# A change to a kernel

A Trainium2 kernel in Tile for eight cores. Each change is traced through the code before it is run; then its result is given, and at the end why.

## The inputs

From the reference program:

~~~python
kernel_name = 'mk_adaln_d1_jaxref_r4_3e8f2e'
~~~

The reference program's inputs, by name, type and shape, before any split over the cores:

~~~text
L0_attn_x: bfloat16 [4, 512, 512]
L0_attn_Wxproj: bfloat16 [257, 512]
L0_attn_Winproj: bfloat16 [128, 512]
L0_attn_Woutproj: bfloat16 [512, 128]
L0_attn_conv_w: bfloat16 [512, 1, 4]
L0_attn_conv_b: bfloat16 [512]
L0_attn_A_log: bfloat16 [128]
L0_attn_D: bfloat16 [512]
L0_ffn_w_router: bfloat16 [2, 512]
L0_ffn_w_fc: bfloat16 [2, 2048, 512]
L0_ffn_w_proj: bfloat16 [2, 512, 2048]
L0_c: bfloat16 [4, 512]
L0_wmod: bfloat16 [512, 3072]
~~~

## The kernel

This version passes the check below.

~~~python
import numpy as np
import concourse.bass as bass
import concourse.tile as tile
from concourse import mybir
from concourse.kernels.custom_comms.mesh import tile_mesh_alltoall_device
from concourse.libnrt import PhysicalAddress, get_dma_mask_from_physical
F32 = mybir.dt.float32
BF16 = mybir.dt.bfloat16
F16 = mybir.dt.float16
I32 = mybir.dt.int32
AF = mybir.ActivationFunctionType
ALU = mybir.AluOpType
ET = mybir.EngineType
L, D, S, H = 512, 512, 128, 2048
T = 256
DT = D // 128
HT = H // 128
BLK = 32
NS = 256 + BLK
XB = 128 - BLK
EPS = 1e-5
HM_SCALE = 1.0 / 64
PIECES = ((0, 1, 0, 256), (1, 2, 0, 256), (0, 1, 256, 512), (1, 2, 256, 512))
def input_shard_spec():
    b = ("core_a", "core_b")
    return {"L0_attn_x": (b, None, None), "L0_wmod": (None, b + ("hbm",))}
def kernel(tc, ins, outs):
    nc = tc.nc
    out = outs[0]
    g = lambda n: ins["L0_" + n]
    x, cvec, wmod = g("attn_x"), g("c"), g("wmod")
    Wx, Win, Wout = g("attn_Wxproj"), g("attn_Winproj"), g("attn_Woutproj")
    conv_w, conv_b, A_log, Dv = g("attn_conv_w"), g("attn_conv_b"), g("attn_A_log"), g("attn_D")
    w_r, w_fc, w_pj = g("ffn_w_router"), g("ffn_w_fc"), g("ffn_w_proj")
    V, A, G, P, SP = nc.vector, nc.scalar, nc.gpsimd, nc.tensor, nc.sync
    with (
        tc.sbuf_pool(name="sb", bufs=1) as sb,
        tc.sbuf_pool(name="wk", bufs=3) as wk,
        tc.psum_pool(name="ps", bufs=8) as ps,
    ):
        def psum(shape, dt=F32, name="ps"):
            return ps.tile(shape, dt, tag="bank", name=name)
        def st(shape, dt, name):
            return sb.tile(shape, dt, name=name)
        res = [st([128, j1 - j0, hi - lo], BF16, f"res{i}") for i, (j0, j1, lo, hi) in enumerate(PIECES)]
        every = [st([128, 8, j1 - j0, hi - lo], BF16, f"every{i}") for i, (j0, j1, lo, hi) in enumerate(PIECES)]
        with tc.manual_schedule(), nc.allow_non_contiguous_dma(reason="tiny vectors"):
            A.preload_act_table_set("natural_log_exp_and_others")
            ct = st([16, 128], BF16, "ct")
            SP.dma_start(out=ct[:], in_=cvec.rearrange("b (k p) -> (b k) p", p=128))
            cw = st([128, DT, 4], BF16, "cw")
            G.dma_start(out=cw[:], in_=conv_w[:, 0, :].rearrange("(k p) t -> p k t", p=128))
            wsh = st([128, DT, 384], BF16, "wsh")
            A.dma_start(out=wsh[:], in_=wmod.rearrange("(k p) n -> p k n", p=128))
            pid = SP.partition_id()
            half = pid % 2
            xq = st([3, D], BF16, "xq")
            SP.dma_start(out=xq[:], in_=x[0][bass.ds(half * (T - 3), 3), :])
            xo = st([128, 2, D], BF16, "xo")
            SP.dma_start(out=xo[:], in_=x[0].rearrange("(n p) d -> p n d", p=128)[:, bass.ds(half * 2, 2), :])
            winn = st([128, D], BF16, "winn")
            SP.dma_start(out=winn[:], in_=Win[:, :])
            wo = st([128, DT, S], BF16, "wo")
            SP.dma_start(out=wo[:], in_=Wout.rearrange("(k p) s -> p k s", p=128))
            rows = [st([n, 128], BF16, f"rows{n}") for n in (12, 9)]
            ROWS = ((0, 0, 4, Wx[2 * S].rearrange("(k p) -> k p", p=128)),
                    (0, 4, 12, w_r.rearrange("e (k p) -> (e k) p", p=128)),
                    (1, 0, 4, conv_b.rearrange("(k p) -> k p", p=128)),
                    (1, 4, 8, Dv.rearrange("(k p) -> k p", p=128)),
                    (1, 8, 9, A_log.rearrange("(o p) -> o p", o=1)))
            vecs = [st([128, n], F32, f"vecs{n}") for n in (12, 9)]
            wd, wrc = vecs[0][:, 0:4], vecs[0][:, 4:12].rearrange("p (e k) -> p e k", e=2)
            cbf, dv, al = vecs[1][:, 0:4], vecs[1][:, 4:8], vecs[1][:, 8:9]
            def row_load(i):
                t, lo, hi, src = ROWS[i]
                SP.dma_start(out=rows[t][lo:hi, :], in_=src)
            def to_vecs(t):
                n = rows[t].shape[0]
                pt = psum([128, 12], BF16, "pvec")
                P.transpose(pt[:, 0:n], rows[t][:], idb[0:n, 0:n])
                return lambda: V.tensor_copy(vecs[t][:], pt[:, 0:n])
            row_load(0)
            row_load(1)
            wfn = st([128, 4, D], BF16, "wfn")
            SP.dma_start(out=wfn[:], in_=w_fc[0, 0:512, :].rearrange("(n p) d -> p n d", p=128))
            tb = np.zeros((8, 128, 9), np.float32)
            for r in range(8):
                tb[r, :, 8] = r % 2
                if r % 2 == 0:
                    tb[r, :, r + 1] = 1
            tbl = nc.inline_tensor(tb)
            who = st([128, 1, 9], F32, "who")
            SP.dma_start(out=who[:], in_=tbl[bass.ds(pid, 1), :, :].rearrange("a p o -> p a o"))
            flag = who[:, 0, 8:9]
            for i in range(2, 5):
                row_load(i)
            wfT = st([128, 2, DT, H], BF16, "wfT")
            wpT = [st([128, 2, HT, 256], BF16, f"wpT{c}") for c in range(2)]
            wxT = st([128, DT, 2 * S], BF16, "wxT")
            winT = st([128, DT, S], BF16, "winT")
            def wf_load(e, lo, hi):
                SP.dma_start_transpose(out=wfT[:, e, :, lo:hi], in_=w_fc[e, lo:hi, :])
            def wpc(e, ht, lo, hi):
                return wpT[lo // 256][:, e, ht, lo % 256:(hi - 1) % 256 + 1]
            def wp_load(e, lo, hi):
                SP.dma_start_transpose(out=wpT[lo // 256][:, e, :, lo % 256:(hi - 1) % 256 + 1], in_=w_pj[e, lo:hi, :])
            silu_e = st([16, 128], F32, "silu_e")
            A.activation(silu_e[:], ct[:], AF.Exp, scale=-1.0)
            A.activation(silu_e[:], silu_e[:], AF.Ln, bias=1.0)
            A.activation(silu_e[:], silu_e[:], AF.Exp, scale=-1.0)
            warm = st([128, 512], BF16, "warm")
            V.memset(warm[:], 0.25)
            iota = st([128, 2, NS], F16, "iota")
            for j in range(2):
                for c0, c1, s0 in ((0, 128, 0), (128, 256, 128 + BLK), (256, NS, 128)):
                    G.iota(iota[:, j, c0:c1], pattern=[[1, c1 - c0]], base=s0 - 128 * j,
                           channel_multiplier=-1, allow_small_or_imprecise_dtypes=True)
            tok = st([128, 2], F32, "tok")
            G.iota(tok[:], pattern=[[128, 2]], base=0, channel_multiplier=1, allow_small_or_imprecise_dtypes=True)
            nst = st([128, 2], F32, "nst")
            G.iota(nst[:], pattern=[[-128, 2]], base=NS, channel_multiplier=-1, allow_small_or_imprecise_dtypes=True)
            ones_h = st([128, 128], F16, "ones_h")
            G.memset(ones_h[:], 1.0)
            eps_t = st([128, 1], F32, "eps_t")
            G.memset(eps_t[:], EPS)
            ones_f = st([128, 128], F32, "ones_f")
            G.memset(ones_f[:], 1.0)
            mones = st([128, 128], F16, "mones")
            G.memset(mones[:], -1.0)
            zero = st([128, T], F32, "zero")
            G.memset(zero[:], 0.0)
            perm = st([128, 2, 384], BF16, "perm")
            G.memset(perm[:, :, NS:], 0.0)
            yt = [st([128, 2, 128], BF16, f"yt{c}") for c in range(2)]
            for c in range(2):
                G.memset(yt[c][:, :, BLK:], 0.0)
            R = st([128, DT, 4], F16, "R")
            G.memset(R[:, :, 2], 1.0)
            G.memset(R[:, :, 3], 0.0)
            id16 = st([128, 128], F16, "id16")
            V.tensor_scalar(id16[:], iota[:, 0, 0:128], 0.0, None, ALU.is_equal)
            idb = st([128, 128], BF16, "idb")
            V.tensor_copy(idb[:], id16[:])
            po = [psum([128, D], F32, f"po{j}") for j in range(2)]
            small = psum([128, 32], F32, "small")
            warm_b = psum([128, 512], F32, "warm_b")
            def warmup(n, pt=warm_b):
                for i in range(n):
                    P.matmul(pt[:], warm[:, 0:128], warm[:], start=True, stop=True, skip_group_check=True)
            warmup(7)
            sc = st([128, 4, DT], F16, "sc")
            scr = st([16, 128], F16, "scr")
            msend = st([128, 8, 3], F32, "msend")
            mod = st([128, 8, 3], F32, "mod")
            modc = mod[:].rearrange("p r m -> p (r m)")
            sa_, ca_, ga_, sb_, cb_, gb_ = [modc[:, 4 * i:4 * i + 4] for i in range(6)]
            dk = [st([128, 4, 128], F16, f"dk{d}") for d in range(DT)]
            def taps(d, eng=V, ks=range(4)):
                for k in ks:
                    eng.tensor_scalar(dk[d][:, k, :], id16[:], cwf[:, d, k:k + 1], None, ALU.mult)
            cwf = st([128, DT, 4], F32, "cwf")
            A.copy(cwf[:], cw[:])
            def taps_a(d, ks):
                for k in ks:
                    A.activation(dk[d][:, k, :], id16[:], AF.Copy, scale=cwf[:, d, k:k + 1])
            taps_a(0, range(4))
            taps_a(2, (0, 1))
            tri = st([128, 2, 128], F16, "tri")
            trc = st([128, 128], F16, "trc")
            V.tensor_scalar(trc[:], iota[:, 0, 0:128], 0.0, -1.0, ALU.is_ge, ALU.mult)
            def tri_j(j):
                V.tensor_scalar(tri[:, j, :], id16[:], nst[:, j:j + 1], None, ALU.mult)
                V.tensor_add(tri[:, j, :], tri[:, j, :], trc[:])
            tri_j(0)
            V.tensor_mul(scr[:], silu_e[:], ct[:])
            pt16 = psum([128, 16], F16, "tpc")
            P.transpose(pt16[:], scr[:], id16[0:16, 0:16])
            tri_j(1)
            st6 = st([128, 3, 6], F32, "st6")
            mvq = st([3, 2], F32, "mvq")
            V.bn_stats(st6[0:3, 2, :], xq[:])
            V.tensor_copy(sc[:].rearrange("p b k -> p (b k)"), pt16[:])
            V.bn_aggr(mvq[:], st6[0:3, 2, :])
            warmup(1)
            pm = psum([128, 3, 4], F32, "pm")
            for m in range(3):
                for k in range(DT):
                    P.matmul(pm[:, m, :], wsh[:, k, m * 128:(m + 1) * 128], sc[:, :, k], start=k == 0, stop=k == DT - 1)
            xT = st([128, DT, T], BF16, "xT")
            ptx = psum([128, DT, T], BF16, "ptx")
            for d in range(DT):
                for j in range(2):
                    P.transpose(ptx[:, d, j * 128:(j + 1) * 128], xo[:, j, d * 128:(d + 1) * 128], idb[:])
            vec0 = to_vecs(0)
            pwin = psum([128, DT, S], BF16, "pwin")
            for d in range(DT):
                P.transpose(pwin[:, d, :], winn[:, d * 128:(d + 1) * 128], idb[:])
            for j in range(2):
                P.matmul(po[j][:], idb[:], xo[:, j, :], start=True, stop=False, skip_group_check=True)
            warmup(1)
            V.bn_stats(st6[:, 0, :], xo[:, 0, :])
            for h in range(2):
                V.tensor_copy(msend[:, h::2, :], pm[:].rearrange("p m b -> p b m"))
            tile_mesh_alltoall_device(tc, mod[:], msend[:], replica_groups=[list(range(8))])
            SP.dma_start_transpose(out=wxT[:], in_=Wx[0:2 * S, :])
            wf_load(0, 512, 1536)
            n16 = st([128, 2, D], F16, "n16")
            nq = st([3, D], F16, "nq")
            mv1 = st([128, 2, 2], F32, "mv1")
            rs1 = st([128, 2], F32, "rs1")
            rsq = st([3, 1], F32, "rsq")
            V.bn_aggr(mv1[:, 0, :], st6[:, 0, :])
            V.bn_stats(st6[:, 1, :], xo[:, 1, :])
            V.bn_aggr(mv1[:, 1, :], st6[:, 1, :])
            vec0()
            def rstd(o, var, n=128):
                A.activation(o, var, AF.Ln, bias=eps_t[0:n, :])
                A.activation(o, o, AF.Exp, scale=-0.5)
            rstd(rs1[:, 0:1], mv1[:, 0, 1:2])
            rstd(rsq[:], mvq[:, 1:2], 3)
            rstd(rs1[:, 1:2], mv1[:, 1, 1:2])
            A.copy(winT[:], pwin[:])
            taps_a(2, (2, 3))
            V.tensor_scalar(n16[:, 0, :], xo[:, 0, :], mv1[:, 0, 0:1], rs1[:, 0:1], ALU.subtract, ALU.mult)
            V.tensor_scalar(nq[:], xq[:], mvq[:, 0:1], rsq[:], ALU.subtract, ALU.mult)
            ca1 = st([128, 4], F32, "ca1")
            V.tensor_scalar(ca1[:], ca_, 1.0, None, ALU.add)
            V.tensor_scalar(n16[:, 1, :], xo[:, 1, :], mv1[:, 1, 0:1], rs1[:, 1:2], ALU.subtract, ALU.mult)
            taps(3, G, (0, 1))
            wdr = st([128, DT, 128], BF16, "wdr")
            G.tensor_copy(wdr[:], wd.unsqueeze(2).to_broadcast([128, DT, 128]))
            taps(3, G, (2, 3))
            ptt = [psum([128, 2, T], F16, f"tp{i}") for i in range(2)]
            for j in range(2):
                for d in range(DT):
                    P.transpose(ptt[d % 2][:, d // 2, j * 128:(j + 1) * 128], n16[:, j, d * 128:(d + 1) * 128], id16[:])
            ptq = psum([128, DT, 4], F16, "tpq")
            for d in range(DT):
                P.transpose(ptq[:, d, 0:3], nq[:, d * 128:(d + 1) * 128], id16[0:3, 0:3])
            caf = st([128, 4], F32, "caf")
            V.tensor_scalar(caf[:], ca_, 1.0, flag, ALU.add, ALU.mult)
            saf = st([128, 4], F32, "saf")
            V.tensor_scalar(saf[:], sa_, flag, None, ALU.mult)
            hTa = st([128, DT, T + 4], F16, "hT")
            for d in range(DT):
                o, i = hTa[:, d, 3:3 + T], ptt[d % 2][:, d // 2, :]
                if d % 2 == 0:
                    V.tensor_scalar(o, i, ca1[:, d:d + 1], sa_[:, d:d + 1], ALU.mult, ALU.add)
                else:
                    A.activation(o, i, AF.Identity, scale=ca1[:, d:d + 1], bias=sa_[:, d:d + 1])
            taps_a(1, (0,))
            A.copy(xT[:, 0:2, :], ptx[:, 0:2, :])
            hq = st([128, DT, 3], F32, "hq")
            V.tensor_mul(hq[:], ptq[:, :, 0:3], caf[:].unsqueeze(2).to_broadcast([128, DT, 3]))
            V.tensor_add(hTa[:, :, 0:3], hq[:], saf[:].unsqueeze(2).to_broadcast([128, DT, 3]))
            wdc = st([128, DT], F32, "wdc")
            G.tensor_sub(wdc[:], wrc[:, 1, :], wrc[:, 0, :])
            sb1 = st([128, 8], F32, "sb1")
            G.tensor_copy(sb1[:, 0:4], sb_)
            G.tensor_scalar(sb1[:, 4:8], cb_, 1.0, None, ALU.add)
            wrj = st([128, 2, DT], F32, "wrj")
            G.tensor_mul(wrj[:, 0, :], sb1[:, 4:8], wdc[:])
            G.tensor_mul(wrj[:, 1, :], sb1[:, 0:4], wdc[:])
            taps(1, G, (1,))
            gsrc = modc.rearrange("p (x y) -> p x y", y=12)[:, :, 8:12]
            g2 = st([128, 2, 4], F32, "g2")
            gab = st([128, 2, 4], F32, "gab")
            gtmp = st([128, 2, 4], F32, "gtmp")
            V.tensor_scalar(g2[:], gsrc, 2.0, None, ALU.mult)
            V.tensor_scalar(gab[:], gsrc, 0.0, 0.5, ALU.is_ge, ALU.subtract)
            V.scalar_tensor_tensor(gtmp[:], g2[:], -1.0, g2[:], ALU.mult, ALU.max)
            V.scalar_tensor_tensor(gab[:], gtmp[:], 0.5, gab[:], ALU.max, ALU.mult)
            ga, gcl = gab[:, 0, :], gab[:, 1, :]
            sp_ = st([128, 2], F32, "sp_")
            V.tensor_reduce(sp_[:], wrj[:], mybir.AxisListType.X, ALU.add)
            to_vecs(1)()
            taps(1, V, (2, 3))
            gas = st([128, DT], F32, "gas")
            G.tensor_scalar(gas[:], ga, 1.0 / HM_SCALE, None, ALU.mult)
            dg = st([128, DT], F32, "dg")
            G.tensor_mul(dg[:], ga, dv)
            wog = st([128, DT, S], F16, "wog")
            def wog_d(eng, d):
                eng.tensor_scalar(wog[:, d, :], wo[:, d, :], gas[:, d:d + 1], None, ALU.mult)
            wog_d(G, 0)
            wog_d(G, 1)
            xc = [st([128, T], F16, f"xc{d}") for d in range(DT)]
            pd = psum([128, T], F32, "pd")
            def conv(d, mid=None):
                pt = psum([128, T], F32, "conv")
                for k in (3, 0, 1, 2):
                    P.matmul(pt[:], dk[d][:, k, :], hTa[:, d, k:k + T], start=k == 3, stop=k == 2)
                if mid:
                    mid()
                if d == 3:
                    A.activation(xc[d][:], pt[:], AF.Identity, bias=cbf[:, d:d + 1])
                else:
                    V.tensor_scalar(xc[d][:], pt[:], cbf[:, d:d + 1], None, ALU.add)
            def proj(pt, w, i):
                for d in (0, 2, 3, 1):
                    P.matmul(pt[:], w[:, d, :], i(d), start=d == 0, stop=d == 1)
            own = lambda d: hTa[:, d, 3:T + 3]
            delta = st([128, T], F32, "delta")
            dA = st([128, T], F32, "dA")
            def step(ds):
                for d in ds:
                    P.matmul(pd[:], wdr[:, d, :], hTa[:, d, 3:T + 3], start=d == 0, stop=d == 3)
            step((0, 2, 1))
            conv(0, lambda: step((3,)))
            u = st([128, T], F32, "u")
            A.activation(u[:], pd[:], AF.Abs)
            A.activation(u[:], u[:], AF.Exp, scale=-1.0)
            A.activation(u[:], u[:], AF.Ln, bias=1.0)
            pS = small[:, 0:2]
            P.matmul(pS, ones_f[:], sp_[:], start=True, stop=True, skip_group_check=True)
            S01 = st([128, 2], F32, "S01")
            V.tensor_copy(S01[:], pS)
            S0m = st([128, 1], F32, "S0m")
            V.tensor_scalar(S0m[:], S01[:, 0:1], -1.0 / D, None, ALU.mult)
            a_neg = st([128, 1], F32, "a_neg")
            A.activation(a_neg[:], al, AF.Exp)
            S0n = st([128, 4], F32, "S0n")
            A.activation(S0n[:, 2:3], S01[:, 1:2], AF.Abs)
            conv(2)
            wrp = st([128, DT], F32, "wrp")
            G.tensor_scalar(wrp[:], wrj[:, 0, :], S0m[:], None, ALU.add)
            G.tensor_copy(R[:, :, 0], wrp[:])
            G.tensor_sub(R[:, :, 1], wrp[:], R[:, :, 0])
            RD32 = st([128, DT, 2], F32, "RD32")
            RD = st([128, DT, 4], F16, "RD")
            G.tensor_mul(RD32[:, :, 0], wrp[:], dg[:])
            G.tensor_copy(RD32[:, :, 1], dg[:])
            G.tensor_copy(RD[:, :, 0::2], RD32[:])
            G.tensor_sub(RD[:, :, 1::2], RD32[:], RD[:, :, 0::2])
            V.scalar_tensor_tensor(delta[:], pd[:], 0.0, u[:], ALU.max, ALU.add)
            conv(3)
            wpn = st([128, H], BF16, "wpn")
            A.dma_start(out=wpn[:, 0:H // 2], in_=w_pj[0, 0:128, 0:H // 2])
            A.dma_start(out=wpn[:, H // 2:], in_=w_pj[0, 0:128, H // 2:])
            A.copy(xT[:, 2:4, :], ptx[:, 2:4, :])
            conv(1)
            V.tensor_scalar(a_neg[:], a_neg[:], -1.0, None, ALU.mult)
            wog_d(V, 2)
            wog_d(V, 3)
            A.activation(dA[:], delta[:], AF.Exp, scale=a_neg[:])
            dD = st([128, DT, 128], F16, "dD")
            for d in range(2):
                G.tensor_scalar(dD[:, d, :], id16[:], dg[:, d:d + 1], None, ALU.mult)
            bup = st([128, T], F32, "bup")
            bu = st([128, T], F32, "bu")
            hs = st([128, T], F32, "hs")
            pB = psum([128, T], F32, "pB")
            proj(pB, wxT[:, :, 0:S], own)
            V.tensor_mul(bup[:], delta[:], pB[:])
            px = psum([128, T], F32, "px")
            proj(px, winT[:], lambda d: xc[d][:])
            V.tensor_mul(bu[:], px[:], bup[:])
            V.tensor_tensor_scan(hs[:], dA[:], bu[:], 0.0, ALU.mult, ALU.add)
            hsend = st([128, 8, 1], F32, "hsend")
            hrecv = st([128, 8, 1], F32, "hrecv")
            V.tensor_scalar(hsend[:, :, 0], who[:, 0, 0:8], hs[:, T - 1:T], None, ALU.mult)
            tile_mesh_alltoall_device(tc, hrecv[:], hsend[:], replica_groups=[list(range(8))])
            wf_load(0, 1536, 2048)
            wf_load(1, 0, 1024)
            wf_load(1, 1024, 2048)
            for p in ((0, 128, 256), (1, 0, 256), (0, 256, 512), (1, 256, 384), (1, 384, 512)):
                wp_load(*p)
            pC = psum([128, T], F32, "pC")
            proj(pC, wxT[:, :, S:2 * S], own)
            cs = st([128, T], F32, "cs")
            A.activation(cs[:], pC[:], AF.Copy, scale=HM_SCALE)
            for d in range(2, DT):
                A.activation(dD[:, d, :], id16[:], AF.Copy, scale=dg[:, d:d + 1])
            gb_rep = st([128, DT, 128], F16, "gb_rep")
            G.tensor_copy(gb_rep[:], gcl.unsqueeze(2).to_broadcast([128, DT, 128]))
            G.tensor_mul(S0n[:, 0:1], S01[:, 1:2], S0n[:, 2:3])
            G.tensor_copy(S0n[:, 1:2], S0n[:, 0:1])
            G.tensor_scalar(S0n[:, 3:4], S0n[:, 0:1], -1.0 / D, None, ALU.mult)
            pv = small[:, 4:8]
            for d in range(DT):
                P.matmul(pv, wog[:, d, :], R[:, d, :], start=d == 0, stop=d == DT - 1, skip_group_check=True)
            v0 = st([128, 4], F32, "v0")
            A.copy(v0[:], pv)
            def wf_group(d):
                pt = psum([128, 512], BF16, "tpwf")
                for n in range(4):
                    P.transpose(pt[:, n * 128:(n + 1) * 128], wfn[:, n, d * 128:(d + 1) * 128], idb[:])
                return lambda: A.copy(wfT[:, 0, d, 0:512], pt[:])
            def wp_group(i):
                pt = psum([128, 8, 128], BF16, "tpwp")
                for n in range(8):
                    P.transpose(pt[:, n, :], wpn[:, (i * 8 + n) * 128:(i * 8 + n + 1) * 128], idb[:])
                return pt, wpT[0][:, 0, i * 8:i * 8 + 8, 0:128]
            pw = psum([128, D], F16, "tpw")
            for d in range(DT):
                P.transpose(pw[:, d * 128:(d + 1) * 128], wog[:, d, :], id16[:])
            woT = st([128, D], F16, "woT")
            A.copy(woT[:], pw[:])
            wf_group(0)()
            wf_group(1)()
            qa = small[:, 8:16].rearrange("p (j q) -> p j q", j=2)
            qm = small[:, 16:20].rearrange("p (j q) -> p j q", j=2)
            for j in range(2):
                for d in range(DT):
                    P.matmul(qa[:, j, :], xT[:, d, j * 128:(j + 1) * 128], R[:, d, :], start=d + j == 0, stop=False,
                             skip_group_check=True)
                for d in range(DT):
                    P.matmul(qa[:, j, :], xc[d][:, j * 128:(j + 1) * 128], RD[:, d, :], start=False, stop=d == DT - 1,
                             skip_group_check=True)
            qc = st([128, 2, 4], F32, "qc")
            q0 = st([128, 2, 2], F32, "q0")
            qs = st([128, 2, 2], F32, "qs")
            wf_group(2)()
            for j in range(2):
                for d in range(DT):
                    P.matmul(po[j][:, d * 128:(d + 1) * 128], xc[d][:, j * 128:(j + 1) * 128], dD[:, d, :],
                             start=False, stop=False, skip_group_check=True)
            wf_group(3)()
            gbr = st([128, D], F32, "gbr")
            prow = psum([128, 512], F32, "row_gb")
            for d in range(DT):
                P.matmul(prow[:, d * 128:(d + 1) * 128], gb_rep[:, d, :], id16[:], start=True, stop=True, skip_group_check=True)
            A.copy(gbr[:], prow[:])
            v32 = st([128, 2], F32, "v32")
            V.tensor_add(v32[:], v0[:, 0::2], v0[:, 1::2])
            cum = st([128, T], F32, "cum")
            V.tensor_tensor_scan(cum[:], dA[:], zero[:], 1.0, ALU.mult, ALU.add)
            vv = st([128, 4], F16, "vv")
            V.tensor_copy(vv[:, 0::2], v32[:])
            V.tensor_copy(qc[:], qa)
            h0 = st([128, 1], F32, "h0")
            V.tensor_reduce(h0[:], hrecv[:, :, 0], mybir.AxisListType.X, ALU.add)
            V.tensor_sub(vv[:, 1::2], v32[:], vv[:, 0::2])
            V.tensor_add(q0[:], qc[:, :, 0::2], qc[:, :, 1::2])
            hm = st([128, T], F16, "hm")
            hf = st([128, T], F32, "hf")
            for j in range(2):
                js = slice(j * 128, (j + 1) * 128)
                V.scalar_tensor_tensor(hf[:, js], cum[:, js], h0[:], hs[:, js], ALU.mult, ALU.add)
            for j in range(2):
                js = slice(j * 128, (j + 1) * 128)
                V.tensor_mul(hm[:, js], hf[:, js], cs[:, js])
            warm_c = psum([128, 512], F32, "warm_c")
            def po_hm(j):
                P.matmul(po[j][:], hm[:, j * 128:(j + 1) * 128], woT[:], start=False, stop=True, skip_group_check=True)
            po_hm(0)
            for j in range(2):
                for k in range(2):
                    P.matmul(qm[:, j, :], hm[:, j * 128:(j + 1) * 128], vv[:, k::2], start=j + k == 0, stop=k == 1,
                             skip_group_check=True)
            po_hm(1)
            warmup(1, warm_c)
            wpa = wp_group(0)
            wpb = wp_group(1)
            junk = st([128, D], F32, "junk")
            ssq = st([128, 2], F32, "ssq")
            sm = st([128, 2], F32, "sm")
            za = st([128, 2], F32, "za")
            zz = st([128, 2], F32, "zz")
            n2 = [st([128, D], BF16, f"n2{j}") for j in range(2)]
            zq = qs[:, :, 0]
            for j in range(2):
                A.activation(junk[:], po[j][:], AF.Square, accum_out=ssq[:, j:j + 1])
            V.tensor_add(qs[:], qm, q0[:])
            V.tensor_scalar(sm[:], qs[:, :, 1], -1.0 / D, None, ALU.mult)
            V.scalar_tensor_tensor(za[:], zq, -1.0, zq, ALU.mult, ALU.max)
            em = st([128, 2], F32, "em")
            V.tensor_mul(em[:], sm[:], sm[:])
            V.tensor_mul(zz[:], za[:], zq)
            V.tensor_scalar(em[:], em[:], -1.0, EPS, ALU.mult, ALU.add)
            V.tensor_scalar(n2[0][:, 0:256], po[0][:, 0:256], sm[:, 0:1], None, ALU.add)
            V.scalar_tensor_tensor(zz[:], em[:], S0n[:, 1:2], zz[:], ALU.mult, ALU.add)
            e1 = st([128, 2], F16, "e1")
            V.scalar_tensor_tensor(e1[:], ssq[:], S0n[:, 3:4], zz[:], ALU.mult, ALU.is_lt)
            rsb = st([128, 2], BF16, "rsb")
            rsf = st([128, 2], F32, "rsf")
            rs2 = st([128, 2], F32, "rs2")
            for j in range(2):
                A.activation(rs2[:, j:j + 1], ssq[:, j:j + 1], AF.Ln, bias=em[:, j:j + 1], scale=1.0 / D)
            A.activation(rs2[:], rs2[:], AF.Exp, scale=-0.5)
            V.tensor_scalar(n2[0][:, 256:], po[0][:, 256:], sm[:, 0:1], None, ALU.add)
            A.activation(n2[1][:], po[1][:], AF.Identity, bias=sm[:, 1:2])
            pr = small[:, 20:23]
            P.matmul(pr[:, 0:1], tri[:, 0, :], e1[:, 0:1], start=True, stop=True, skip_group_check=True)
            P.matmul(pr[:, 1:2], mones[:], e1[:, 0:1], start=True, stop=False, skip_group_check=True)
            P.matmul(pr[:, 1:2], tri[:, 1, :], e1[:, 1:2], start=False, stop=True, skip_group_check=True)
            P.matmul(pr[:, 2:3], ones_h[:], e1[:, 0:1], start=True, stop=False, skip_group_check=True)
            P.matmul(pr[:, 2:3], ones_h[:], e1[:, 1:2], start=False, stop=True, skip_group_check=True)
            pos = pr
            for j in range(2):
                V.tensor_scalar(perm[:, j, 0:NS], iota[:, j, :], pos[:, j:j + 1], rs2[:, j:j + 1], ALU.is_equal, ALU.mult)
            eo_i = st([128, 1], I32, "eo_i")
            A.copy(wpa[1], wpa[0][:])
            h2T = st([128, DT, NS], BF16, "h2T")
            permT = st([128, 3, T], BF16, "permT")
            parts = ((0, 128), (128, NS))
            gb = [[psum([128, 2, hi - lo], F32, f"gat{lo}{i}") for i in range(2)] for lo, hi in parts]
            for b, (lo, hi) in enumerate(parts):
                for j in range(2):
                    for d in range(DT):
                        P.matmul(gb[b][d // 2][:, d % 2, :], n2[j][:, d * 128:(d + 1) * 128], perm[:, j, lo:hi],
                                 start=j == 0 and d % 2 == 0, stop=j == 1, skip_group_check=True)
                for d in (0, 2, 1, 3):
                    o, i = h2T[:, d, lo:hi], gb[b][d // 2][:, d % 2, :]
                    if d >= 2:
                        V.tensor_scalar(o, i, sb1[:, 4 + d:5 + d], sb1[:, d:d + 1], ALU.mult, ALU.add)
                    else:
                        A.activation(o, i, AF.Identity, scale=sb1[:, 4 + d:5 + d], bias=sb1[:, d:d + 1])
            A.copy(wpb[1], wpb[0][:])
            V.tensor_scalar(eo_i[:], pos[:, 2:3], 128.5, None, ALU.is_gt)
            posc = st([128, 2], F32, "posc")
            V.tensor_copy(posc[:], pos[:, 0:2])
            nd = st([128, 1], F32, "nd")
            V.tensor_scalar(nd[:], pos[:, 2:3], 128.0, None, ALU.subtract)
            V.tensor_mul(nd[:], nd[:], nd[:])
            ext_i = st([128, 1], I32, "ext_i")
            V.tensor_scalar(ext_i[:], nd[:], BLK * BLK + 0.5, None, ALU.is_gt)
            z = st([128, 2], F32, "z")
            V.tensor_copy(rsb[:], rs2[:])
            V.tensor_copy(rsf[:], rsb[:])
            V.tensor_mul(z[:], zq, rs2[:])
            x1 = st([128, 2, D], F32, "x1")
            A.copy(x1[:, 0, :], po[0][:])
            V.tensor_copy(x1[:, 1, :], po[1][:])
            pw_ = st([128, 2], F32, "pw_")
            A.activation(pw_[:], z[:], AF.Abs, bias=S01[:, 1:2])
            A.activation(pw_[:], pw_[:], AF.Exp, scale=-1.0)
            V.tensor_scalar_add(pw_[:], pw_[:], 1.0)
            V.tensor_mul(pw_[:], pw_[:], rsf[:])
            V.reciprocal(pw_[:], pw_[:])
            COL = ((0, 128), (128, 128), (256, BLK))
            aT = [st([128, HT, w], BF16, f"aT{b}") for b, (_, w) in enumerate(COL)]
            def of_e(a):
                return a.rearrange("p o n -> p (o n)")
            def fc(pt, e, h, w, hts):
                for i, ht in enumerate(hts):
                    for d in range(DT):
                        P.matmul(pt[:, i * w:(i + 1) * w], wfT[:, e, d, ht * 128:(ht + 1) * 128], h(d),
                                 start=d == 0, stop=d == DT - 1)
            pend = []
            def act_end():
                if pend:
                    V.tensor_mul(*pend.pop())
            def act(pt, out):
                n = pt.shape[0]
                hb = wk.tile([128, 512], BF16, name="hb")[0:n, :]
                mx = wk.tile([128, 512], BF16, name="mx")[0:n, :]
                A.copy(hb, pt)
                V.tensor_scalar(mx, hb, 0.25, None, ALU.mult)
                act_end()
                V.tensor_max(mx, mx, hb)
                pend.append((out, mx, hb))
            def chosen(fn):
                with tc.If(eo > 0) as cmp:
                    fn(1)
                with cmp.Else():
                    fn(0)
            def flat(a):
                return a.rearrange("p h t -> p (h t)")
            hcol = lambda b: (lambda d: h2T[:, d, COL[b][0]:COL[b][0] + COL[b][1]])
            for e in range(2):
                for h4 in range(HT // 4):
                    pt = psum([128, 512], F32, "fc")
                    fc(pt, e, hcol(e), 128, range(h4 * 4, h4 * 4 + 4))
                    act(pt[:], flat(aT[e][:, h4 * 4:(h4 + 1) * 4, :]))
                    if e == h4 == 0:
                        ptp3 = psum([128, 3, T], BF16, "tpp")
                        for j in range(2):
                            for b, c0 in enumerate((0, 128, 256)):
                                P.transpose(ptp3[:, b, j * 128:(j + 1) * 128], perm[:, j, c0:c0 + 128], idb[:])
                        A.copy(permT[:], ptp3[:])
            eo = P.value_load(eo_i[0:1, 0:1], min_val=0, max_val=1)
            pts = psum([128, 512], F32, "fc")
            chosen(lambda e: fc(pts, e, hcol(2), BLK, range(HT)))
            act(pts[:], flat(aT[2][:]))
            act_end()
            CS = ((0, 256), (256, 384), (384, 512))
            ys = [[st([128, hi - lo], BF16, f"ys{c}{e}") for e in range(2)] for c, (lo, hi) in enumerate(CS)]
            yo = st([128, D], BF16, "yo")
            def proj_e(c, e, mid=None):
                lo, hi = CS[c]
                pt = psum([128, hi - lo], F32, "pj")
                for ht in range(HT):
                    if mid and ht == HT // 2:
                        mid()
                    P.matmul(pt[:], aT[e][:, ht, :], wpc(e, ht, lo, hi), start=ht == 0, stop=ht == HT - 1)
                V.tensor_mul(ys[c][e][:], pt[:], gbr[:, lo:hi])
            def proj_o(c):
                pt = psum([128, 2, BLK], F32, "pj")
                def part(e):
                    for k in range(2):
                        for ht in range(HT):
                            P.matmul(pt[:, k, :], wpT[c][:, e, ht, k * 128:(k + 1) * 128], aT[2][:, ht, :],
                                     start=ht == 0, stop=ht == HT - 1, skip_group_check=True)
                chosen(part)
                V.tensor_mul(yt[c][:, :, 0:BLK], pt[:], gcl[:, 2 * c:2 * c + 2].unsqueeze(2).to_broadcast([128, 2, BLK]))
                def back():
                    py = psum([128, 256], BF16, "tpo")
                    for k in range(2):
                        P.transpose(py[:, k * 128:(k + 1) * 128], yt[c][:, k, :], idb[:])
                    A.copy(yo[:, c * 256:(c + 1) * 256], py[:])
                return back
            def fin(pts, c, blks, first, last):
                lo, hi = CS[c]
                for j in range(2):
                    for blk in blks:
                        y = yo[:, lo:hi] if blk == 2 else ys[c][blk][:]
                        P.matmul(pts[j][:], permT[:, blk, j * 128:(j + 1) * 128], y, start=blk == first, stop=blk == last)
            def fin_out(pts, c):
                lo, hi = CS[c]
                for j in range(2):
                    r = res[lo // 256 * 2 + j][:, 0, lo % 256:(hi - 1) % 256 + 1]
                    V.scalar_tensor_tensor(r, pts[j][:], pw_[:, j:j + 1], x1[:, j, lo:hi], ALU.mult, ALU.add)
            proj_e(0, 0)
            proj_e(0, 1)
            back = proj_o(0)
            proj_e(1, 0)
            back()
            pb = st([128, 2], F32, "pb")
            aX = st([128, HT, XB], BF16, "aX")
            pTX = st([XB, T], BF16, "pTX")
            yX = st([XB, D], BF16, "yX")
            def corr_x(lo, hi, pt):
                py = pt[0:XB, 0:hi - lo]
                for ht in range(HT):
                    P.matmul(py, aX[:, ht, :], of_e(wpT[lo // 256][:, bass.ds(eo, 1), ht, :]), start=ht == 0,
                             stop=ht == HT - 1)
                V.tensor_mul(yX[:, lo:hi], py, gbr[0:XB, lo:hi])
            def add_x(lo, hi, pts):
                for j in range(2):
                    pt = pts[j][:, 0:hi - lo]
                    P.matmul(pt, pTX[:, j * 128:(j + 1) * 128], yX[:, lo:hi], start=True, stop=True)
                    V.scalar_tensor_tensor(x1[:, j, lo:hi], pt, pb[:, j:j + 1], x1[:, j, lo:hi], ALU.mult, ALU.add)
            ext = nc.values_load(ext_i[0:1, 0:1], engines=[ET.PE, ET.Activation, ET.DVE], min_val=0, max_val=1)
            with tc.If(ext > 0):
                xs = st([128, 2], F32, "xs")
                xa = st([128, 2], F32, "xa")
                xe = st([128, 2], F32, "xe")
                bad = st([128, 2], F32, "bad")
                V.tensor_add(xa[:], posc[:], tok[:])
                V.tensor_scalar(xs[:], xa[:], -2.0, NS - 1.0, ALU.mult, ALU.add)
                V.tensor_copy(xe[:], e1[:])
                V.tensor_mul(xs[:], xs[:], xe[:])
                V.tensor_add(xs[:], xs[:], xa[:])
                V.tensor_scalar(xs[:], xs[:], 128.0 + BLK, None, ALU.subtract)
                V.tensor_scalar(bad[:], xs[:], 0.0, None, ALU.is_ge)
                V.tensor_scalar(xs[:], xs[:], tok[:, 0:1], None, ALU.subtract)
                permX = st([128, 2, XB], BF16, "permX")
                for j in range(2):
                    V.tensor_scalar(permX[:, j, :], iota[:, 0, 0:XB], xs[:, j:j + 1], rsf[:, j:j + 1], ALU.is_equal, ALU.mult)
                hX = st([128, DT, XB], BF16, "hX")
                ptg_x = psum([128, 512], F32, "gatX")
                for d in range(DT):
                    pt = ptg_x[:, d * XB:(d + 1) * XB]
                    for j in range(2):
                        P.matmul(pt, n2[j][:, d * 128:(d + 1) * 128], permX[:, j, :], start=j == 0, stop=j == 1)
                    V.tensor_scalar(hX[:, d, :], pt, sb1[:, 4 + d:5 + d], sb1[:, d:d + 1], ALU.mult, ALU.add)
                aXt = st([XB, H], BF16, "aXt")
                ptf_x = [psum([128, 512], F32, "fcX") for _ in range(2)]
                ptp = psum([128, 1024], BF16, "tpX")
                for i in range(4):
                    pt = ptf_x[i % 2][0:XB, :]
                    for d in range(DT):
                        P.matmul(pt, hX[:, d, :], of_e(wfT[:, bass.ds(eo, 1), d, i * 512:(i + 1) * 512]), start=d == 0,
                                 stop=d == DT - 1)
                    act(pt, aXt[:, i * 512:(i + 1) * 512])
                    act_end()
                for i in range(2):
                    for ht in range(8):
                        P.transpose(ptp[:, ht * XB:(ht + 1) * XB], aXt[:, (i * 8 + ht) * 128:(i * 8 + ht + 1) * 128],
                                    idb[0:XB, 0:XB])
                    V.tensor_copy(flat(aX[:, i * 8:(i + 1) * 8, :]), ptp[:, 0:8 * XB])
                for j in range(2):
                    P.transpose(ptp[0:XB, j * 128:(j + 1) * 128], permX[:, j, :], idb[:])
                V.tensor_copy(pTX[:], ptp[0:XB, 0:T])
                corr_x(0, 256, ptf_x[0])
                V.tensor_mul(pb[:], pw_[:], bad[:])
                add_x(0, 256, (ptf_x[1], ptg_x))
                V.tensor_sub(pw_[:], pw_[:], pb[:])
            f0 = [psum([128, 256], F32, "fin") for j in range(2)]
            fin(f0, 0, (0, 1, 2), 0, 2)
            fin_out(f0, 0)
            proj_e(2, 0)
            proj_e(1, 1)
            with tc.If(ext > 0):
                ptx2 = [psum([128, 256], F32, "finX") for j in range(2)]
                corr_x(256, 512, ptx2[0])
                add_x(256, 512, (ptx2[1], ptx2[0]))
            back = proj_o(1)
            f1 = [psum([128, 128], F32, "fin") for j in range(2)]
            f2 = [psum([128, 128], F32, "fin") for j in range(2)]
            proj_e(2, 1, back)
            fin(f1, 1, (0, 1, 2), 0, 2)
            fin_out(f1, 1)
            fin(f2, 2, (0, 2), 0, 1)
            fin(f2, 2, (1,), 0, 1)
            fin_out(f2, 2)
        outv = out.rearrange("b (h j p) d -> p (b h) j d", h=2, j=2)
        with tc.collective(replica_groups=[list(range(8))], shared_outs=[e[:] for e in every], sems=len(PIECES)) as cc:
            recv = list(cc.sems)
            for arm in tc.SwitchCoreId([ET.Pool, ET.SP], n=128):
                rank = arm.logical % 8
                if rank == 0:
                    tot = 0
                    for r in range(1, 8):
                        tot += bin(_mask(arm, r, 0)).count("1")
                    cc.wait_entry_barrier(synchronizes=[e[:] for e in every])
                    for i, (j0, j1, lo, hi) in enumerate(PIECES):
                        nc.gpsimd.dma_start(out=outv[:, 0, j0:j1, lo:hi], in_=res[i][:])
                        cc.wait_inc(recv[i], tot, acquire=[every[i][:]])
                        nc.sync.dma_start(out=outv[:, 1:8, j0:j1, lo:hi], in_=every[i][:, 1:8])
                else:
                    pa = _core(arm, 0)
                    for i in range(len(PIECES)):
                        cc.remote_dma(every[i][:, rank], res[i][:], remote_sem=recv[i], pid=pa.pnc, routing_id=pa.rid,
                                      dma_engine_mask=_mask(arm, rank, 0))
def _core(arm, r):
    from concourse.libnrt import logical_to_physical_core_id
    lg = arm.logical - arm.logical % 8 + r
    return PhysicalAddress.from_phys(logical_to_physical_core_id(lg), node_id=arm.pa.node_id)
def _mask(arm, src, dst):
    return get_dma_mask_from_physical(_core(arm, src).phys, _core(arm, dst).phys)
~~~

## The check

Each version is built for the chip and then run in the instruction-level simulator with its race detector on. The run must end, and the outputs must be finite and agree with the reference within bounds. A version can fail by a data race, a semaphore race, a deadlock, NaN or inf, wrong values, a read of memory that it has not written, or a refusal by the build. The simulator fills memory that was never written with NaN and refuses most reads of bytes that still belong to an earlier tile. Tile gives a tile its slot at its first write; tiles of one tag take their slots in the order in which the code first writes them, while other ready work may be reordered; a deadlock over slots is found when the kernel is built.

## Change 1, to the kernel above

~~~diff
--- before.py
+++ after.py
@@ -62,27 +62,20 @@
             SP.dma_start(out=winn[:], in_=Win[:, :])
             wo = st([128, DT, S], BF16, "wo")
             SP.dma_start(out=wo[:], in_=Wout.rearrange("(k p) s -> p k s", p=128))
-            rows = [st([n, 128], BF16, f"rows{n}") for n in (12, 9)]
+            rows = [st([n, 128], BF16, f"rows{n}") for n in (16, 5)]
             ROWS = ((0, 0, 4, Wx[2 * S].rearrange("(k p) -> k p", p=128)),
                     (0, 4, 12, w_r.rearrange("e (k p) -> (e k) p", p=128)),
-                    (1, 0, 4, conv_b.rearrange("(k p) -> k p", p=128)),
-                    (1, 4, 8, Dv.rearrange("(k p) -> k p", p=128)),
-                    (1, 8, 9, A_log.rearrange("(o p) -> o p", o=1)))
-            vecs = [st([128, n], F32, f"vecs{n}") for n in (12, 9)]
+                    (0, 12, 16, conv_b.rearrange("(k p) -> k p", p=128)),
+                    (1, 0, 4, Dv.rearrange("(k p) -> k p", p=128)),
+                    (1, 4, 5, A_log.rearrange("(o p) -> o p", o=1)))
+            vecs = [st([128, n], F32, f"vecs{n}") for n in (16, 5)]
             wd, wrc = vecs[0][:, 0:4], vecs[0][:, 4:12].rearrange("p (e k) -> p e k", e=2)
-            cbf, dv, al = vecs[1][:, 0:4], vecs[1][:, 4:8], vecs[1][:, 8:9]
+            cbf, dv, al = vecs[0][:, 12:16], vecs[1][:, 0:4], vecs[1][:, 4:5]
             def row_load(i):
                 t, lo, hi, src = ROWS[i]
                 SP.dma_start(out=rows[t][lo:hi, :], in_=src)
-            def to_vecs(t):
-                n = rows[t].shape[0]
-                pt = psum([128, 12], BF16, "pvec")
-                P.transpose(pt[:, 0:n], rows[t][:], idb[0:n, 0:n])
-                return lambda: V.tensor_copy(vecs[t][:], pt[:, 0:n])
             row_load(0)
             row_load(1)
-            wfn = st([128, 4, D], BF16, "wfn")
-            SP.dma_start(out=wfn[:], in_=w_fc[0, 0:512, :].rearrange("(n p) d -> p n d", p=128))
             tb = np.zeros((8, 128, 9), np.float32)
             for r in range(8):
                 tb[r, :, 8] = r % 2
@@ -92,8 +85,11 @@
             who = st([128, 1, 9], F32, "who")
             SP.dma_start(out=who[:], in_=tbl[bass.ds(pid, 1), :, :].rearrange("a p o -> p a o"))
             flag = who[:, 0, 8:9]
-            for i in range(2, 5):
-                row_load(i)
+            row_load(2)
+            wfn = st([128, 4, D], BF16, "wfn")
+            SP.dma_start(out=wfn[:], in_=w_fc[0, 0:512, :].rearrange("(n p) d -> p n d", p=128))
+            row_load(3)
+            row_load(4)
             wfT = st([128, 2, DT, H], BF16, "wfT")
             wpT = [st([128, 2, HT, 256], BF16, f"wpT{c}") for c in range(2)]
             wxT = st([128, DT, 2 * S], BF16, "wxT")
@@ -147,7 +143,7 @@
             def warmup(n, pt=warm_b):
                 for i in range(n):
                     P.matmul(pt[:], warm[:, 0:128], warm[:], start=True, stop=True, skip_group_check=True)
-            warmup(7)
+            warmup(6)
             sc = st([128, 4, DT], F16, "sc")
             scr = st([16, 128], F16, "scr")
             msend = st([128, 8, 3], F32, "msend")
@@ -175,35 +171,38 @@
             V.tensor_mul(scr[:], silu_e[:], ct[:])
             pt16 = psum([128, 16], F16, "tpc")
             P.transpose(pt16[:], scr[:], id16[0:16, 0:16])
+            warmup(1)
             tri_j(1)
             st6 = st([128, 3, 6], F32, "st6")
             mvq = st([3, 2], F32, "mvq")
+            V.tensor_copy(sc[:].rearrange("p b k -> p (b k)"), pt16[:])
             V.bn_stats(st6[0:3, 2, :], xq[:])
-            V.tensor_copy(sc[:].rearrange("p b k -> p (b k)"), pt16[:])
             V.bn_aggr(mvq[:], st6[0:3, 2, :])
-            warmup(1)
             pm = psum([128, 3, 4], F32, "pm")
             for m in range(3):
                 for k in range(DT):
                     P.matmul(pm[:, m, :], wsh[:, k, m * 128:(m + 1) * 128], sc[:, :, k], start=k == 0, stop=k == DT - 1)
+            for h in range(2):
+                V.tensor_copy(msend[:, h::2, :], pm[:].rearrange("p m b -> p b m"))
+            warmup(2)
             xT = st([128, DT, T], BF16, "xT")
             ptx = psum([128, DT, T], BF16, "ptx")
             for d in range(DT):
                 for j in range(2):
                     P.transpose(ptx[:, d, j * 128:(j + 1) * 128], xo[:, j, d * 128:(d + 1) * 128], idb[:])
-            vec0 = to_vecs(0)
-            pwin = psum([128, DT, S], BF16, "pwin")
+            pwv = psum([128, 640], BF16, "pwin")
+            pwin = pwv[:, 0:512].rearrange("p (d s) -> p d s", d=DT)
             for d in range(DT):
                 P.transpose(pwin[:, d, :], winn[:, d * 128:(d + 1) * 128], idb[:])
             for j in range(2):
                 P.matmul(po[j][:], idb[:], xo[:, j, :], start=True, stop=False, skip_group_check=True)
+            P.transpose(pwv[:, 512:528], rows[0][:], idb[0:16, 0:16])
             warmup(1)
             V.bn_stats(st6[:, 0, :], xo[:, 0, :])
-            for h in range(2):
-                V.tensor_copy(msend[:, h::2, :], pm[:].rearrange("p m b -> p b m"))
             tile_mesh_alltoall_device(tc, mod[:], msend[:], replica_groups=[list(range(8))])
             SP.dma_start_transpose(out=wxT[:], in_=Wx[0:2 * S, :])
             wf_load(0, 512, 1536)
+            wf_load(0, 1536, 2048)
             n16 = st([128, 2, D], F16, "n16")
             nq = st([3, D], F16, "nq")
             mv1 = st([128, 2, 2], F32, "mv1")
@@ -212,14 +211,14 @@
             V.bn_aggr(mv1[:, 0, :], st6[:, 0, :])
             V.bn_stats(st6[:, 1, :], xo[:, 1, :])
             V.bn_aggr(mv1[:, 1, :], st6[:, 1, :])
-            vec0()
+            V.tensor_copy(vecs[0][:], pwv[:, 512:528])
             def rstd(o, var, n=128):
                 A.activation(o, var, AF.Ln, bias=eps_t[0:n, :])
                 A.activation(o, o, AF.Exp, scale=-0.5)
             rstd(rs1[:, 0:1], mv1[:, 0, 1:2])
             rstd(rsq[:], mvq[:, 1:2], 3)
             rstd(rs1[:, 1:2], mv1[:, 1, 1:2])
-            A.copy(winT[:], pwin[:])
+            A.copy(winT[:], pwin)
             taps_a(2, (2, 3))
             V.tensor_scalar(n16[:, 0, :], xo[:, 0, :], mv1[:, 0, 0:1], rs1[:, 0:1], ALU.subtract, ALU.mult)
             V.tensor_scalar(nq[:], xq[:], mvq[:, 0:1], rsq[:], ALU.subtract, ALU.mult)
@@ -273,7 +272,8 @@
             ga, gcl = gab[:, 0, :], gab[:, 1, :]
             sp_ = st([128, 2], F32, "sp_")
             V.tensor_reduce(sp_[:], wrj[:], mybir.AxisListType.X, ALU.add)
-            to_vecs(1)()
+            P.transpose(pwv[:, 528:533], rows[1][:], idb[0:5, 0:5])
+            V.tensor_copy(vecs[1][:], pwv[:, 528:533])
             taps(1, V, (2, 3))
             gas = st([128, DT], F32, "gas")
             G.tensor_scalar(gas[:], ga, 1.0 / HM_SCALE, None, ALU.mult)
@@ -335,8 +335,6 @@
             V.scalar_tensor_tensor(delta[:], pd[:], 0.0, u[:], ALU.max, ALU.add)
             conv(3)
             wpn = st([128, H], BF16, "wpn")
-            A.dma_start(out=wpn[:, 0:H // 2], in_=w_pj[0, 0:128, 0:H // 2])
-            A.dma_start(out=wpn[:, H // 2:], in_=w_pj[0, 0:128, H // 2:])
             A.copy(xT[:, 2:4, :], ptx[:, 2:4, :])
             conv(1)
             V.tensor_scalar(a_neg[:], a_neg[:], -1.0, None, ALU.mult)
@@ -356,11 +354,13 @@
             proj(px, winT[:], lambda d: xc[d][:])
             V.tensor_mul(bu[:], px[:], bup[:])
             V.tensor_tensor_scan(hs[:], dA[:], bu[:], 0.0, ALU.mult, ALU.add)
+            V.memset(wpn[:, 0:1], 0.0)
             hsend = st([128, 8, 1], F32, "hsend")
             hrecv = st([128, 8, 1], F32, "hrecv")
             V.tensor_scalar(hsend[:, :, 0], who[:, 0, 0:8], hs[:, T - 1:T], None, ALU.mult)
             tile_mesh_alltoall_device(tc, hrecv[:], hsend[:], replica_groups=[list(range(8))])
-            wf_load(0, 1536, 2048)
+            SP.dma_start(out=wpn[:, 0:H // 2], in_=w_pj[0, 0:128, 0:H // 2])
+            SP.dma_start(out=wpn[:, H // 2:], in_=w_pj[0, 0:128, H // 2:])
             wf_load(1, 0, 1024)
             wf_load(1, 1024, 2048)
             for p in ((0, 128, 256), (1, 0, 256), (0, 256, 512), (1, 256, 384), (1, 384, 512)):
@@ -677,10 +677,10 @@
                 V.tensor_mul(pb[:], pw_[:], bad[:])
                 add_x(0, 256, (ptf_x[1], ptg_x))
                 V.tensor_sub(pw_[:], pw_[:], pb[:])
+            proj_e(2, 0)
             f0 = [psum([128, 256], F32, "fin") for j in range(2)]
             fin(f0, 0, (0, 1, 2), 0, 2)
             fin_out(f0, 0)
-            proj_e(2, 0)
             proj_e(1, 1)
             with tc.If(ext > 0):
                 ptx2 = [psum([128, 256], F32, "finX") for j in range(2)]
~~~

### Trace

1. The diff, in order.
- `rows`/`vecs` change from sizes (12, 9) to (16, 5). `conv_b` moves to rows 12:16 of table 0, `Dv` to 0:4 and `A_log` to 4:5 of table 1.
- `to_vecs` and its two "pvec" PSUM tiles go.
- `wfn` loads after `row_load(2)`; `row_load(3)` and `row_load(4)` follow it.
- `warmup(7)` becomes 6, with 1 after the `pt16` transpose and 2 after `pm`; the 1 before `pm` goes.
- The `sc` copy moves ahead of `bn_stats`, and the `msend` copies move right behind `pm`.
- `pwin` becomes a view of columns 0:512 of `pwv` [128, 640] BF16. Columns 512:528 and 528:533 take the vector transposes.
- `wf_load(0, 1536, 2048)` moves to before the second exchange.
- The `wpn` loads move from the Activation queue to SP, behind a new `V.memset(wpn[:, 0:1], 0.0)`.
- `proj_e(2, 0)` moves ahead of `f0`.

2. Table indices. `ROWS` fills table 0 at 0:4, 4:12, 12:16, which is 16 rows, all written. Table 1 gets 0:4 and 4:5, which is 5 rows, all written. The views follow: `wd` 0:4, `wrc` 4:12 (2 by 4), `cbf = vecs[0][:, 12:16]`, `dv = vecs[1][:, 0:4]`, `al = vecs[1][:, 4:5]`. Every view names the same vector as before. `vecs` total stays 84 bytes per partition (64 + 20 against 48 + 36), and the two `rows` tiles stay 256 bytes each.

3. Are the vectors written before use? `vecs[0]` is written by `V.tensor_copy(vecs[0][:], pwv[:, 512:528])`, in the place of the old `vec0()`. Its first reader, `G.tensor_copy(wdr[:], wd...)`, comes later. `cbf` is first read in `conv(0)`, later still. `vecs[1]` is written right after `sp_`; `dg` (reads `dv`) and `a_neg` (reads `al`) come after. Closed by those positions.

4. The transposes into `pwv`. The first takes `rows[0][:]` [16, 128] with `idb[0:16, 0:16]` to [128, 16]; the second takes [5, 128] with `idb[0:5, 0:5]` to [128, 5]. Output and input are both BF16. 640 x 2 = 1280 bytes fits one 2 KiB bank. Columns 512 and 528 start at bytes 1024 and 1056, both multiples of 4.
 The count of 5 is odd: the Trainium skill's PSUM page states that a 2-byte transpose writes word pairs and zeroes the half-word after an odd last element. That half-word is column 533, which nothing reads, so the extra write lands on spare bytes.

5. Does a transpose into this bank spoil neighbours? The same page states that it clears the bank's written bits, not the data. Columns 0:512 are later only read by `A.copy(winT[:], pwin)`, and no matmul accumulates in `pwv`. The open group in `po[j]` (`stop=False`) is in separate tiles, hence separate banks. No partial sum is lost.

6. Could PE write 528:533 while Activation still reads 0:512 or Vector reads 512:528, a bank conflict? All three touch one tile, `pwv`. Tile serialises accesses of two engines to one bank within a tensor, and it generates the waits itself. The second transpose therefore waits for `winT` and `vecs[0]`. Those copies need only work that stands earlier in the code, so there is no cycle.

7. Bank slots: tag "bank", 8 slots, first writes in code order: `warm_b` (1), `pt16` (2), `pm` (3), `ptx` (4), `pwv` (5), `po[0]` (6), `po[1]` (7), `ptt[0]` (8). `ptt[1]` needs a free slot: `pt16` was last read by the `sc` copy, earlier in the code. `ptq` can take the slot of `pm`, last read by the `msend` copies. At the second vector transpose the live set is `ptx`, `pwv`, two `po`, two `ptt` and `ptq`, which is 7; `warm_b` ended with the `warmup(1)` after `po`.
 `pd` is first written in `step((0, 2, 1))`, after `pwv`'s last reader. `conv(0)` needs one more; `ptt` and `ptq` were last read by the `hTa` and `hq` lines above. `small` enters at `pS`. With `ptx`, two `po`, `pd` and `small` live, three slots serve `conv`. Each wait points to earlier code, so holding `pwv` longer makes no slot cycle.

8. The early part. `pt16` → `sc` → `pm` → `msend`: Vector waits for PE at `sc`, and PE for Vector before `pm`. `tri_j(1)` and `bn_stats` need only constants and `xq`. `msend` now waits for `pm` before `V.bn_stats(st6[:, 0, :], ...)`, while PE's next work (`warmup(2)`, `xo` transposes) needs nothing from Vector later than `idb`. The loop over h still fills `msend[:, 0::2]` and `[:, 1::2]`, all 8 slots, before the exchange. The chain is acyclic. Warmup matmuls go only to `warm_b` with `start=True`.

9. The moved weight load. `wf_load(0, 1536, 2048)` writes columns 1536:2048 of `wfT[:, 0]`. With 512:1536 by the other load and 0:512 by `wf_group`, expert 0 is complete, as before. Does a transpose near the second exchange invite the crossbar hazard? The skill's hang page warns about transposes next to remote writes. Tile serialises transposes with collectives and remote sends; all the transposes remain on SP, so no second transpose stream appears. The body of `tile_mesh_alltoall_device` is not printed. On the printed lines, this moves only when the load runs.

10. The `wpn` gate. `V.memset(wpn[:, 0:1], 0.0)` writes one BF16 column in SBUF, legal for Vector. The first SP DMA overwrites columns 0:1024, including column 0, so it is ordered behind the memset by a write-after-write dependency. The second fills 1024:2048. Had the memset come after the DMA, column 0 would be zeroed; here it precedes both in the code. The readers, the `wp_group` transposes, come after `po_hm(1)` and depend on both DMAs.
 Can SP wait forever? The memset follows the `hs` scan, which needs `px`, `pB`, `delta`: all from the first exchange and SP loads issued earlier. None needs the later `wf_load(1, ...)` or `wp_load` transfers.
 Removing the two DMAs from Activation removes no wait another line relied on: the neighbours touch `xT` and `dA`.

11. `proj_e(2, 0)` earlier. It reads `aT[0]`, `wpT[1][:, 0, :, 128:256]` and `gbr`, and writes `ys[2][0]` [128, 128]. `aT[0]` is complete and `wp_load(0, 256, 512)` supplies those weights. `ys[2][0]` is read only by `fin(f2, 2, (0, 2), 0, 1)`, much later.
 It takes one slot, freed by its own `V.tensor_mul`, before `f0` takes two; `po` and `small` are past their last reads (`x1`, `posc`, `nd`). `f0` reads `ys[0]` and `yo[:, 0:256]`, both written before `If(ext)`, and `pw_` and `x1`, which `proj_e` does not touch. Same values result.

12. Weighing. No hunk leaves unwritten bytes, an illegal operand or a slot cycle. The riskiest new access is the late transpose into `pwv[:, 528:533]`, sharing a bank with reads by Activation and Vector; Tile's same-bank ordering within the tile closes it, with `V.tensor_copy(vecs[1][:], pwv[:, 528:533])` the last use before `pd`. A remainder of doubt lies in the unprinted exchange helper beside the moved transpose. The expectation is a pass.

Verdict before the run: it passes the check (chance of passing: 88 in 100).

### Result

The version passed the check.

## Why change 1 passed

A near version read memory that it had not written, or went out of bounds:

~~~text
concourse.bass_interp.WorkerFailure: Worker process crashed during simulation: 1 (exit code 1), 3 (exit code 1), 4 (exit code 1), 5 (exit code 1), 6 (exit code 1), 7 (exit code 1), 8 (exit code 1)
Worker 1 raised RuntimeError: Attempt to read data for sbuf tensor vecs5_133 (id: 24) accessed memory that's uninitialized
(The other workers' errors are in this exception's `raised`, and on stderr.)
~~~

From that version to this one:

~~~diff
--- before.py
+++ after.py
@@ -273,4 +273,6 @@
             sp_ = st([128, 2], F32, "sp_")
             V.tensor_reduce(sp_[:], wrj[:], mybir.AxisListType.X, ALU.add)
+            P.transpose(pwv[:, 528:533], rows[1][:], idb[0:5, 0:5])
+            V.tensor_copy(vecs[1][:], pwv[:, 528:533])
             taps(1, V, (2, 3))
             gas = st([128, DT], F32, "gas")
@@ -305,6 +307,4 @@
                     P.matmul(pd[:], wdr[:, d, :], hTa[:, d, 3:T + 3], start=d == 0, stop=d == 3)
             step((0, 2, 1))
-            P.transpose(pwv[:, 528:533], rows[1][:], idb[0:5, 0:5])
-            V.tensor_copy(vecs[1][:], pwv[:, 528:533])
             conv(0, lambda: step((3,)))
             u = st([128, T], F32, "u")
~~~

The easiest place to break is the second half of the vector load. After the regrouping, `dv` and `al` live in `vecs[1]`, which only `V.tensor_copy(vecs[1][:], pwv[:, 528:533])` writes. Their first reader is `G.tensor_mul(dg[:], ga, dv)`, a few lines below. In this version the transpose and that copy stand directly after the `sp_` reduction, ahead of `dg`, so Tile records a read after a write and makes Pool wait for Vector.

The near version had the same two lines after `step((0, 2, 1))`, thus after the `dg` line. A read traced before the write has no producer to wait for. The message fits: worker 1 read `vecs5_133`, the five-column tile, while uninitialized. It does not name the reading instruction, but `dg` is the only reader of that tile that stood ahead of the moved write: `a_neg` reads `al` only after `conv(0)`, which follows the copy.

The deciding rule comes from the code together with Tile's tracking of dependencies in traced order: a wait is made only for a writer that precedes the reader. `cbf` is not exposed to this, since it moved to `vecs[0]`, written much earlier. In the kernel before the change, `to_vecs(1)()` stood at the same place and protected `dv` and `al` alike.

The trace in hindsight. The forecast was right. Step 3 decided it: it placed the `vecs[1]` write after `sp_` and before `dg` and `a_neg`. Step 12 ranked the bank sharing of `pwv` as the riskiest access instead; the near version broke on the order that step 3 closed.

Step 7 is false in its live set of 7 at the second vector transpose. The `hTa` and `hq` lines, the last readers of the two `ptt` tiles and `ptq`, stand ahead of that transpose, as the step itself says one paragraph later. In code order `ptx`, `pwv` and the two `po` tiles remain, which is 4. The overcount is on the safe side, so the conclusion about slots holds.

Step 10 is incomplete in tracing `px`, `pB` and `delta` only to the first exchange and SP loads: the `conv` taps behind `px` come from `cw`, which Pool's queue loads. That load is also issued earlier, so SP still cannot wait forever.

Step 9 rested on the unprinted body of `tile_mesh_alltoall_device`. The pass settles the doubt about the moved `wf_load` for the simulator only; a chip was not run.

To carry over. When small vectors are regrouped into other tiles and their fill is moved, find for each view (`dv`, `al`, `cbf`) the first reader in code order and confirm that the tile's write stands before it.
